# A change to a kernel

A Trainium2 kernel in Tile. Each change is traced through the code before it is run; then its result is given, and at the end why.

## The reference

~~~python
import numpy as np
import jax
import jax.numpy as jnp
def _softmax(x, axis=-1):
    return jax.nn.softmax(x, axis=axis)
def _gelu(x):
    return jax.nn.gelu(x, approximate=True)
def _silu(x):
    return jax.nn.silu(x)
def _sigmoid(x):
    return jax.nn.sigmoid(x)
def _layernorm(x, axis=-1, eps=1e-05):
    m = jnp.mean(x, axis=axis, keepdims=True)
    v = jnp.var(x, axis=axis, keepdims=True)
    return (x - m) / jnp.sqrt(v + eps)
def _scatter_add(tgt, idx, src, axis=0):
    return tgt.at[idx].add(src)
def _segment_sum(src, seg, n):
    return jax.ops.segment_sum(src, seg, n)
kernel_name = 'mk_cond_resid_d2_seqx_r2_4a87ed'
def setup_inputs(seed: int=0):
    np.random.seed(seed)
    _w = jnp.asarray
    def _rec_inputs():
        import jax
        import jax.numpy as jnp
        _rk = jax.random.key(seed)
        x = -0.000125 + 0.9999 * jax.random.normal(jax.random.fold_in(_rk, 1), (4, 1024, 512), jnp.float32)
        _lenS = 1024 - jax.random.randint(jax.random.fold_in(_rk, 7), (4,), 0, max(1, 1024 // 4) + 1, jnp.int32)
        _lenS2 = 1024 - jax.random.randint(jax.random.fold_in(_rk, 8), (4,), 0, max(1, 1024 // 4) + 1, jnp.int32)
        cond_1024 = 0.00513981 + 1.0024 * jax.random.normal(jax.random.fold_in(_rk, 11), (4, 512), jnp.float32)
        return (x, cond_1024)
    x, cond_1024 = _rec_inputs()
    def _L0_cond_setup():
        import jax, jax.numpy as jnp
        import numpy as np
        IN_FEATURES = 512
        OUT_FEATURES = 512
        BATCH = 32
        SEQ = 512
        EPS = 1e-08
        key = jax.random.key(seed)
        k1, k2, k3 = jax.random.split(key, 3)
        Efou = jax.random.normal(k1, (BATCH, SEQ, IN_FEATURES), dtype=jnp.float32)
        y = jax.random.normal(k2, (BATCH, IN_FEATURES), dtype=jnp.float32)
        weight = jax.random.normal(k3, (IN_FEATURES, OUT_FEATURES), dtype=jnp.float32)
        return {'Efou': Efou, 'y': y, 'weight': weight}
    _L0_cond_all = _L0_cond_setup()
    _L0_cond_in = {k: v for k, v in _L0_cond_all.items() if k in ('weight',)}
    del _L0_cond_all
    def _L1_cond_setup():
        import jax, jax.numpy as jnp
        import numpy as np
        D, HS, HE, E, K = (512, 1024, 512, 8, 2)
        B, T = (4, 512)
        N_SHARED = 1
        key = jax.random.key(seed)
        ks = jax.random.split(key, 9)
        g = lambda k, shape, s: jax.random.normal(k, shape, jnp.float32) * s
        return {'x': g(ks[0], (B, T, D), 1.0), 't_emb': g(ks[1], (B, D), 1.0), 'router_W': g(ks[2], (2 * D, E), 0.01), 'router_bias': jnp.zeros((E,), jnp.float32), 'w1': g(ks[3], (D, HS), 0.02), 'w3': g(ks[4], (D, HS), 0.02), 'w2': g(ks[5], (HS, D), 0.02), 'W1e': g(ks[6], (E, D, HE), 0.02), 'W2e': g(ks[7], (E, HE, D), 0.02)}
    _L1_cond_all = _L1_cond_setup()
    _L1_cond_in = {k: v for k, v in _L1_cond_all.items() if k in ('router_W', 'router_bias', 'w1', 'w3', 'w2', 'W1e', 'W2e')}
    del _L1_cond_all
    return {'x': x, 'cond_1024': cond_1024, 'L0_cond_weight': _L0_cond_in['weight'], 'L1_cond_router_W': _L1_cond_in['router_W'], 'L1_cond_router_bias': _L1_cond_in['router_bias'], 'L1_cond_w1': _L1_cond_in['w1'], 'L1_cond_w3': _L1_cond_in['w3'], 'L1_cond_w2': _L1_cond_in['w2'], 'L1_cond_W1e': _L1_cond_in['W1e'], 'L1_cond_W2e': _L1_cond_in['W2e']}
def reference(x, cond_1024, L0_cond_weight, L1_cond_router_W, L1_cond_router_bias, L1_cond_w1, L1_cond_w3, L1_cond_w2, L1_cond_W1e, L1_cond_W2e):
    import jax
    import jax.numpy as jnp
    def _L0_cond_ref(Efou, y, weight):
        import jax, jax.numpy as jnp
        import numpy as np
        IN_FEATURES = 512
        OUT_FEATURES = 512
        BATCH = 32
        SEQ = 512
        EPS = 1e-08
        scale = 1.0 / np.sqrt(np.float32(weight.shape[0]))
        ys = y * scale
        d = jax.lax.rsqrt(jnp.einsum('bi,io->bo', ys * ys, weight * weight) + EPS)
        out = jnp.einsum('bsi,io->bso', Efou * ys[:, None, :], weight) * d[:, None, :]
        return out
    def _L1_cond_ref(x, t_emb, router_W, router_bias, w1, w3, w2, W1e, W2e):
        import jax, jax.numpy as jnp
        import numpy as np
        D, HS, HE, E, K = (512, 1024, 512, 8, 2)
        B, T = (4, 512)
        N_SHARED = 1
        Bb, Tt, C = x.shape
        xf = x.reshape(-1, C)
        tf = jnp.broadcast_to(t_emb[:, None, :], (Bb, Tt, C)).reshape(-1, C)
        N = xf.shape[0]
        shared = jax.nn.silu(xf @ w1) * (xf @ w3) @ w2
        s = jax.nn.sigmoid((jnp.concatenate([xf, tf], axis=-1) @ router_W).astype(jnp.float32))
        sel_scores = s + router_bias
        _, topk_idx = jax.lax.top_k(sel_scores, K)
        s_sel = jnp.take_along_axis(s, topk_idx, axis=1)
        denom = s_sel.sum(axis=1, keepdims=True)
        gates = jnp.where(denom > 1e-09, s_sel / (denom + 1e-09), 1.0 / K).astype(x.dtype)
        combine = jnp.zeros((N, E), x.dtype).at[jnp.arange(N)[:, None], topk_idx].add(gates)
        h = jax.nn.gelu(jnp.einsum('nc,ech->enh', xf, W1e), approximate=False)
        y = jnp.einsum('enh,ehc->enc', h, W2e)
        routed = jnp.einsum('ne,enc->nc', combine, y)
        return ((shared + routed) / (N_SHARED + K)).reshape(Bb, Tt, C)
    x = x + _L0_cond_ref(x, cond_1024, L0_cond_weight)
    x = x + _L1_cond_ref(x, cond_1024, L1_cond_router_W, L1_cond_router_bias, L1_cond_w1, L1_cond_w3, L1_cond_w2, L1_cond_W1e, L1_cond_W2e)
    return x
_drawn_inputs = setup_inputs
def setup_inputs(seed=0):
    import zlib
    import numpy as np
    out = dict(_drawn_inputs(seed))
    spreads = {'L1_cond_router_bias': (0.0, 0.769)}
    factors = {'L1_cond_router_W': 19.985}
    for name, (base, spread) in spreads.items():
        noise = np.random.default_rng([zlib.crc32(name.encode()), seed]).standard_normal(out[name].shape)
        drawn = base * np.exp(spread * noise) if base else spread * noise
        out[name] = jnp.asarray(drawn.astype(out[name].dtype))
    for name, factor in factors.items():
        out[name] = (out[name] * factor).astype(out[name].dtype)
    return out
~~~

## The kernel

This version passes the check below. Parts that the changes do not touch are left out, as marked.

~~~python
import math
from contextlib import ExitStack
import concourse.bass as bass
import concourse.tile as tile
from concourse import mybir
from concourse._compat import with_exitstack
from concourse.bass import ds, ts
FP = mybir.dt.float32
I32 = mybir.dt.int32
U32 = mybir.dt.uint32
AF = mybir.ActivationFunctionType
ALU = mybir.AluOpType
AX = mybir.AxisListType
P = 128
Q = 32
TB = 512
GS = 256
# ... lines 18 to 20 left out
TAIL = 2
# ... lines 22 to 37 left out
):
    nc = tc.nc
    B, S, D = x.shape
    HS = w1.shape[1]
    E, _, HE = w1e.shape
    N = B * S
    KC = D // P
    NB = N // TB
    NS = TB // P
    NT = N // P
    BPB = S // TB
    HSC = HS // P
    HC = HE // P
    SUB = GS // P
    SEGS = GS // Q
    SURE = 2 * N // GS
    NSLOT = SURE + E - 1
    ROWS = NSLOT * GS
    LINES = ROWS // Q
    scale = 1.0 / math.sqrt(D)
    third = 1.0 / 3.0
    early = NB - TAIL
    x_f = x.rearrange("b s d -> (b s) d")
    out_f = out.rearrange("b s d -> (b s) d")
    ctx.enter_context(tc.manual_schedule())
    const = ctx.enter_context(tc.tile_pool(name="const", bufs=1))
    big_pool = ctx.enter_context(tc.tile_pool(name="big", bufs=1))
    keep = ctx.enter_context(tc.tile_pool(name="keep", bufs=1))
    shw = ctx.enter_context(tc.tile_pool(name="shw", bufs=1))
    dram = ctx.enter_context(tc.tile_pool(name="dram", bufs=1, space=bass.MemoryType.DRAM))
# ... lines 68 to 71 left out
    def bank_b(name):
        return ps_b.tile([P, TB], FP, tag="b", name=name)
    x1_d = dram.tile([N, D], FP, name="x1_d")
    ys_d = dram.tile([ROWS, D], FP, name="ys_d")
    base_d = dram.tile([early * TB, D], FP, name="base_d")
# ... lines 77 to 90 left out
    big = [big_pool.tile([P, KC, TB], FP, name=f"big{i}") for i in range(early)]
    PAIRS = early // 2
    idx = [const.tile([P, NT], I32, name=f"idx{i}") for i in range(2)]
    gate = [const.tile([P, NT], FP, name=f"gate{i}") for i in range(2)]
# ... lines 95 to 100 left out
    score = const.tile([P, NT, E], FP, name="score")
# ... lines 102 to 104 left out
    w2_sb = shw.tile([P, HSC, D], FP, name="w2_sb")
    SEG = TB // Q * P
    seg3 = shw.tile([P, 3 * SEG], FP, name="seg3")
    w0t = shw.tile([P, KC * D], FP, name="w0t")
    x1T6 = keep.tile([P, KC, TB], FP, name="x1T6")
    zeros = w0t[:, 3 * KC // 2 * TB // 2 :]
    lin_ctx = ctx.enter_context(ExitStack())
    lin0 = lin_ctx.enter_context(tc.tile_pool(name="lin0", bufs=1))
    late2 = lin_ctx.enter_context(tc.tile_pool(name="late2", bufs=2))
    lin = lin_ctx.enter_context(tc.tile_pool(name="lin", bufs=2))
    cond_sb = late2.tile([B, D], FP, tag="partial", name="cond_sb")
# ... lines 116 to 128 left out
    segs, xTs, x1T = {}, {}, {}
    HALF = TB // 2
    HU, KH, TH = HSC // 2, KC // 2, TB // 2
    def new_seg(blk):
        segs[blk] = seg3[:, ts((blk + 1) % 3, SEG)].rearrange("p (q c) -> p q c", c=P)
    def load_segments_part(eng, blk, lo, n, g):
        v = x_f[ds(blk * TB + lo, n)].rearrange("(q i) (g c) -> g i q c", i=Q, c=P)
        eng.dma_start(out=segs[blk][ts(g, Q), ds(lo // Q, n // Q)], in_=v[g])
    def load_x(eng, blk):
        new_seg(blk)
        for g in range(KC):
            load_segments_part(eng, blk, 0, TB, g)
    def load_w0(eng, g, lo, hi):
        v = w0.rearrange("(g k j) o -> g j k o", g=KC, k=KC)
        eng.dma_start(out=w0_sb[ts(g, Q), lo:hi, :], in_=v[g][:, lo:hi, :])
# ... lines 144 to 153 left out
    pz = bank_b("pz")
    for _ in range(WARM // 2):
# ... lines 156 to 158 left out
    nc.gpsimd.affine_select(
        out=ident4, in_=ident4, compare_op=ALU.not_equal, fill=1.0, base=0, pattern=[[-1, B]], channel_multiplier=1
# ... lines 161 to 164 left out
    for k in range(KC):
        nc.gpsimd.affine_select(
            out=fold[ts(k, Q)],
            in_=fold[ts(k, Q)],
            compare_op=ALU.not_equal,
            fill=1.0,
            base=0,
# ... lines 172 to 174 left out
    rows_to_features(nc.gpsimd, rw_sb, router_w[ds(D, D)])
    nc.gpsimd.memset(rw_pad, 0.0)
    rows_to_features(nc.gpsimd, rw_pad[:, :, :E], router_w[:D])
# ... lines 178 to 181 left out
    pc = bank_b("pc")
    for k in range(KC):
        nc.tensor.transpose(pc[:, ds(k * B, B)], cond_p[:, k], ident4)
    for _ in range(WARM - WARM // 2):
        nc.tensor.matmul(pz, lhsT=idle[:, :P], rhs=idle, start=True, stop=True)
    nc.vector.tensor_copy(condT, pc[:, : KC * B].rearrange("p (k b) -> p k b", b=B))
    nc.vector.tensor_scalar(ysT, condT, scale, None, ALU.mult)
    nc.vector.memset(ys2, 0.0)
    nc.vector.tensor_tensor(ys2[:, :, :B], ysT, ysT, ALU.mult)
    before = const.tile([P, P], FP, name="before")
    nc.gpsimd.memset(before, 0.0)
    nc.gpsimd.affine_select(
        out=before, in_=before, compare_op=ALU.is_ge, fill=1.0, base=0, pattern=[[-1, P]], channel_multiplier=1
    )
    falling = const.tile([P, NT, E], FP, name="falling")
    for e in range(E):
        nc.gpsimd.memset(falling[:, :, e : e + 1], float(E - e))
    steps = const.tile([P, NSLOT], FP, name="steps")
    nc.gpsimd.iota(steps, pattern=[[1, NSLOT]], base=0, channel_multiplier=0, allow_small_or_imprecise_dtypes=True)
    token = const.tile([P, NT], I32, name="token")
    nc.gpsimd.iota(token, pattern=[[P, NT]], base=0, channel_multiplier=1)
    part = const.tile([P, 1], FP, name="part")
    for g in range(KC):
        nc.gpsimd.memset(part[ts(g, Q)], float(g))
# ... lines 206 to 211 left out
    def modulate(wm, b, k):
        nc.vector.tensor_scalar(
# ... lines 214 to 217 left out
            ALU.mult,
        )
    def new_xT(blk):
        xTs[blk] = lin.tile([P, KC, TB], FP, tag="xT", name=f"xT{blk}")
    def turn_x(blk, k, lo=0, n=TB):
        nc.vector.transpose(xTs[blk][:, k, ds(lo, n)], segs[blk][:, ds(lo // Q, n // Q), ts(k, Q)])
    wms = {0: new_wm(0)}
    new_xT(0)
    for k in range(KC):
# ... lines 227 to 231 left out
        if k > 0:
            for g in range(KC):
# ... lines 234 to 236 left out
                else:
                    if g == 0:
                        new_seg(1)
                    load_segments_part(nc.scalar, 1, 0, TB, g)
    for k in range(KC):
        turn_x(0, k, HALF, HALF)
    for k in range(KC):
        nc.vector.tensor_tensor(
# ... lines 245 to 247 left out
            ALU.mult,
        )
    norm_part = late2.tile([P, TB], FP, tag="partial", name="norm_part")
    def norm_by_chunk():
        pn = bank_b("pn")
        for k in range(KC):
            nc.tensor.matmul(
                pn[ts(k, Q)],
# ... lines 256 to 262 left out
    def norm():
        pd = bank_b("pd")
        for oc in range(KC):
            nc.tensor.matmul(
                pd[:, ds(oc * B, B)], lhsT=norm_part[:, ts(oc, P)], rhs=fold[:, :B], start=True, stop=True
            )
        pt = bank_b("pt")
# ... lines 270 to 277 left out
        nc.vector.tensor_scalar(var, pd[:, : KC * B], EPS, None, ALU.add)
# ... lines 279 to 281 left out
        nc.vector.tensor_tensor(newt, dmod, dmod, ALU.mult)
        nc.vector.tensor_tensor(newt, newt, var, ALU.mult)
        nc.vector.tensor_scalar(newt, newt, -0.5, 1.5, ALU.mult, ALU.add)
        nc.vector.tensor_tensor(dmod, dmod, newt, ALU.mult)
        nc.vector.tensor_copy(t_logit, pt[:, : B * E].rearrange("p (b e) -> p b e", e=E))
    def residual(blk, oc, pa):
        b = blk // BPB
        nc.vector.scalar_tensor_tensor(
            x1T[blk][:, oc, :], pa, dmod[:, ds(oc * B + b, 1)], xTs[blk][:, oc, :], ALU.mult, ALU.add
        )
    def turn_back(blk, ks):
        if blk not in backs:
            backs[blk] = late2.tile([P, TB // Q, P], FP, tag="back", name=f"back{blk}")
        for k in ks:
            nc.vector.transpose(backs[blk][:, :, ts(k, Q)], x1T[blk][:, k, :])
        if ks[-1] == KC - 1:
            store_segments(nc.sync, x1_d[ts(blk, TB)], backs[blk])
    partial = {}
    def logits_by_chunk(blk):
        pq = bank_b(f"pq{blk}")
        for k in range(KC):
            nc.tensor.matmul(
                pq[ts(k, Q)],
# ... lines 305 to 310 left out
        partial[blk] = late2.tile([P, TB], FP, tag="partial", name=f"partial{blk}")
        nc.scalar.activation(partial[blk], pq, AF.Copy)
    prs = {}
    def fold_logits(blk, s):
        if s == 0:
            prs[blk] = bank_b(f"pr{blk}")
        nc.tensor.matmul(prs[blk][:, ds(s * E, E)], lhsT=partial[blk][:, ts(s, P)], rhs=fold, start=True, stop=True)
        if s == NS - 1:
            b = blk // BPB
            nc.vector.tensor_tensor(
                score[:, ts(blk, NS), :],
                prs[blk][:, : NS * E].rearrange("p (s e) -> p s e", e=E),
                t_logit[:, b : b + 1, :].to_broadcast([P, NS, E]),
                ALU.add,
            )
    LO, HI = slice(0, TH), slice(TH, TB)
    t_of = {}
    t_tiles = [w0t[:, : 3 * KH * TH]]
    def token_sums(blk):
# ... lines 330 to 332 left out
        t1, t2, t4 = (v[:, n] for n in range(3))
        sub = lambda o, i0, i1: nc.vector.tensor_tensor(o, i0, i1, ALU.subtract)
        sub(t1, b[:, k1, HI], b[:, k1, LO])
        sub(t2, b[:, k2, HI], t1)
        sub(b[:, k1, HI], b[:, k2, HI], b[:, k1, HI])
        sub(t4, b[:, k2, LO], t2)
        t_of[blk] = (t1, t2, b[:, k1, HI], t4)
    def s_views(i, u):
        n = KH * P
        return [seg3[:, ds(((u * 2 + i) * 3 + m) * n, n)].rearrange("p (k c) -> p k c", k=KH) for m in range(3)]
    def weight_sums(u, matrices=(0, 1)):
        for i in matrices:
            s1, s2, s4 = s_views(i, u)
            a11, a12, a21, a22 = (
                w13[i][:, k, ts(2 * u + m, P)] for m in range(2) for k in (slice(0, KH), slice(KH, KC))
            )
            nc.vector.tensor_tensor(s1, a21, a22, ALU.add)
            nc.vector.tensor_tensor(s2, s1, a11, ALU.subtract)
            nc.vector.tensor_tensor(a21, a11, a21, ALU.subtract)
            nc.vector.tensor_tensor(s4, a12, s2, ALU.subtract)
    backs = {}
    for blk in range(NB):
        b = blk // BPB
        if blk < early:
            x1T[blk] = big[blk]
        elif blk == early:
            x1T[blk] = x1T6
        else:
            x1T[blk] = lin0.tile([P, KC, TB], FP, tag="w0sq", name=f"x1T{blk}")
        pas = [bank_a(f"pl{blk}_{oc}") for oc in range(KC)]
        if 2 < blk + 2 < NB:
            load_x(nc.sync, blk + 2)
        def product(oc, k, lo=0, n=TB):
            nc.tensor.matmul(
                pas[oc][:, ds(lo, n)],
                lhsT=wms[b][:, k, oc, :],
                rhs=xTs[blk][:, k, ds(lo, n)],
# ... lines 370 to 385 left out
        elif blk + 1 < NB:
# ... lines 387 to 406 left out
                turn_back(blk, [oc])
        if blk == 1:
            rows_to_features(nc.sync, w13[0], w1)
        if blk == 2:
            rows_to_features(nc.sync, w13[1], w3)
        if blk == 4:
            nc.sync.dma_start(out=w2_sb, in_=w2.rearrange("(k p) d -> p k d", p=P))
        if blk == early - 1:
            weight_sums(0)
        if blk == early:
            token_sums(0)
    def wide(v):
# ... lines 419 to 429 stand in the diff
        later["h"] = [work.tile([P, 2 * TB], FP, name=f"h{i}") for i in range(2)]
        rt = rt_ctx.enter_context(tc.tile_pool(name="rt", bufs=1))
        for name in ("sel", "hit", "one", "two"):
            later[name] = rt.tile([P, NT, E], FP, name=name)
        for name in ("picked", "run"):
            later[name] = rt.tile([P, E, NT], FP, name=name)
        for name in ("top", "den", "live", "half"):
            later[name] = rt.tile([P, NT], FP, name=name)
        for name in ("cnt", "shift", "ns", "upto"):
            later[name] = rt.tile([P, E], FP, name=name)
        later["last"] = rt.tile([P, E + 1], FP, name="last")
        later["full"] = rt.tile([P, E, N // GS], FP, name="full")
        later["edge"] = rt.tile([P, N // GS], FP, name="edge")
        later["own"] = rt.tile([P, NSLOT, E], FP, name="own")
        later["ownf"] = rt.tile([P, NSLOT], FP, name="ownf")
        later["high"] = [rt.tile([P, NT], I32, name=f"high{i}") for i in range(2)]
        later["low"] = [rt.tile([P, NT], I32, name=f"low{i}") for i in range(2)]
# ... lines 447 to 450 left out
    def pick(onehot):
# ... lines 452 to 454 left out
        nc.vector.tensor_tensor(hit, hit, falling, ALU.mult)
        nc.vector.tensor_reduce(top, hit, AX.X, ALU.max)
        nc.vector.tensor_tensor(onehot, falling, wide(top), ALU.is_equal)
    def pick_first():
        nc.vector.tensor_tensor(later["sel"], score, bias_sb.unsqueeze(1).to_broadcast([P, NT, E]), ALU.add)
        pick(later["one"])
    def pick_second():
        one, two, sel = later["one"], later["two"], later["sel"]
        nc.vector.scalar_tensor_tensor(sel, one, LOWEST, sel, ALU.mult, ALU.add)
        pick(two)
    def count():
        one, two, picked, run, last, cnt = (later[n] for n in ("one", "two", "picked", "run", "last", "cnt"))
        nc.vector.tensor_tensor(picked.rearrange("p e t -> p t e"), one, two, ALU.add)
        nc.vector.tensor_tensor_scan(
            run.rearrange("p e t -> p (e t)"), ones, picked.rearrange("p e t -> p (e t)"), 0.0, ALU.mult, ALU.add
        )
        nc.vector.memset(last[:, 0:1], 0.0)
        nc.vector.tensor_copy(last[:, 1:].unsqueeze(2), run[:, :, NT - 1 : NT])
        nc.vector.tensor_tensor(cnt, last[:, 1:], last[:, :E], ALU.subtract)
    def across():
# ... lines 475 to 477 left out
        nc.tensor.matmul(pp[:, ds(E, E)], lhsT=ones[:, :P], rhs=later["cnt"], start=True, stop=True)
    def slots_of_experts():
        pp, cnt, shift, last, edge, full, ns, upto, own, ownf = (
            later[n] for n in ("pp", "cnt", "shift", "last", "edge", "full", "ns", "upto", "own", "ownf")
        )
        nc.vector.tensor_tensor(shift, pp[:, :E], last[:, :E], ALU.subtract)
        nc.vector.tensor_copy(cnt, pp[:, ds(E, E)])
        nc.vector.tensor_scalar(edge, steps[:, : N // GS], float(GS), None, ALU.mult)
        nc.vector.tensor_tensor(
            full,
            cnt.unsqueeze(2).to_broadcast([P, E, N // GS]),
            edge.unsqueeze(1).to_broadcast([P, E, N // GS]),
            ALU.is_gt,
        )
        nc.vector.tensor_reduce(ns, full, AX.X, ALU.add)
        nc.vector.tensor_tensor_scan(upto, ones[:, :E], ns, 0.0, ALU.mult, ALU.add)
# ... lines 494 to 499 left out
        nc.vector.tensor_reduce(ownf, own, AX.X, ALU.add)
        nc.vector.tensor_scalar(owner, ownf[0:1, :], float(E - 1), None, ALU.min)
        nc.vector.tensor_scalar(spare, upto[0:1, E - 1 : E], float(SURE), None, ALU.subtract)
    def positions():
# ... lines 504 to 506 left out
        nc.vector.tensor_tensor(upto, upto, ns, ALU.subtract)
        nc.vector.scalar_tensor_tensor(shift, upto, float(GS), shift, ALU.mult, ALU.add)
        nc.vector.tensor_tensor(run, run, picked, ALU.subtract)
        nc.vector.tensor_tensor(run, run, shift.unsqueeze(2).to_broadcast([P, E, NT]), ALU.add)
        for onehot, i in ((later["one"], 0), (later["two"], 1)):
            nc.vector.tensor_tensor(hit, onehot, run.rearrange("p e t -> p t e"), ALU.mult)
            nc.vector.tensor_reduce(top, hit, AX.X, ALU.add)
# ... lines 514 to 518 left out
    def gates():
        hit, den, live, top, half = (later[n] for n in ("hit", "den", "live", "top", "half"))
        for onehot, g in ((later["one"], gate[0]), (later["two"], gate[1])):
            nc.vector.tensor_tensor(hit, onehot, score, ALU.mult)
            nc.vector.tensor_reduce(g, hit, AX.X, ALU.add)
        nc.vector.tensor_tensor(den, gate[0], gate[1], ALU.add)
        nc.vector.tensor_scalar(live, den, DENOM_MIN, None, ALU.is_gt)
        nc.vector.tensor_scalar(den, den, DENOM_MIN, None, ALU.add)
        nc.vector.reciprocal(top, den)
        nc.vector.tensor_tensor(top, top, live, ALU.mult)
        nc.vector.tensor_scalar(half, live, -0.5, 0.5, ALU.mult, ALU.add)
        for g in gate:
            nc.vector.tensor_tensor(g, g, top, ALU.mult)
            nc.vector.tensor_tensor(g, g, half, ALU.add)
            nc.vector.tensor_scalar(g, g, third, None, ALU.mult)
# ... lines 534 to 536 left out
    def scatter(first, n):
        part_ = slice(first, first + n)
        for i in range(2):
            nc.vector.scalar_tensor_tensor(
# ... lines 541 to 544 left out
                ALU.mult,
                ALU.add,
            )
        for t in range(first, first + n):
            for i in range(2):
# ... lines 550 to 554 left out
                    bounds_check=ROWS - 1,
                )
                for other in scatters:
                    tc.declare_no_dep(ins.ins, other.ins, reason="positions are distinct")
                scatters.append(ins)
    def read_tokens():
        raw = later["toks_raw"]
        v = tok_d.rearrange("(i l) o -> i (l o)", i=Q)
        for g in range(KC):
            nc.sync.dma_start(out=raw[ts(g, Q)], in_=v)
    def segment_index(lo, hi):
        nc.vector.tensor_scalar(toks[:, lo:hi], later["toks_raw"][:, lo:hi], float(KC), part, ALU.mult, ALU.add)
    pumps, passed = {}, []
# ... lines 568 to 580 stand in the diff
            self.blk, self.u = blk, u
            self.seven = False
        def product(self, out, i, n, start):
            blk, u = self.blk, self.u
            b = x1T[blk]
            k1, k2 = slice(0, KH), slice(KH, KC)
            c1, c2 = ts(2 * u, P), ts(2 * u + 1, P)
            w = w13[i]
            if n == 1:
                lhs, rhs = w[:, k1, c1], b[:, k1, LO]
            elif n == 2:
                lhs, rhs = w[:, k2, c1], b[:, k2, LO]
            else:
                t1, t2, t3, t4 = t_of[blk]
                s1, s2, s4 = s_views(i, u)
                lhs, rhs = {
                    3: (s4, b[:, k2, HI]),
                    4: (w[:, k2, c2], t4),
                    5: (s1, t1),
                    6: (s2, t2),
                    7: (w[:, k1, c2], t3),
                }[n]
            for k in range(KH):
                nc.tensor.matmul(
# ... lines 605 to 609 left out
                    skip_group_check=not start,
                )
        def begin(self):
            blk, u = self.blk, self.u
            self.chain = [bank_a(f"ch{i}_{blk}_{u}") for i in range(2)]
            self.other = [bank_a(f"ot{i}_{blk}_{u}") for i in range(2)]
            for i in range(2):
                self.product(self.chain[i][:, LO], i, 1, True)
            for i in range(2):
                self.product(self.other[i][:, LO], i, 2, True)
        def sevens(self):
            for i in range(2):
                self.product(self.other[i][:, HI], i, 7, True)
            self.seven = True
        def evict(self, m, cols):
            for c, p in zip(self.c, self.chain):
                nc.scalar.activation(c[:, m, cols], p[:, LO], AF.Copy)
        def add(self, half, m, cols):
            for c, p in zip(self.c, self.other):
                nc.vector.tensor_tensor(c[:, m, cols], p[:, half], c[:, m, cols], ALU.add)
# ... lines 630 to 635 stand in the diff
                if not self.seven:
                    self.product(self.other[i][:, HI], i, 7, True)
# ... lines 638 to 670 stand in the diff
                self.py[blk] = [bank_b(f"ps{blk}_{s}") for s in range(NS)]
            for s in range(NS):
                nc.tensor.matmul(
                    self.py[blk][s],
                    lhsT=self.h[:, m, ts(s, P)],
                    rhs=w2_sb[:, hc, :],
# ... lines 677 to 696 stand in the diff
        va = w1e.rearrange("e (g k j) h -> e g j k h", g=KC, k=KC, j=Q)
        for g in range(KC):
            nc.sync.dma_start(out=weights[j][0][ts(g, Q)], in_=va[ds(ev, 1), g][0])
    def fetch_second(j):
        ev = expert(j)
        nc.sync.dma_start(out=weights[j][1], in_=w2e.rearrange("e (k p) d -> e p k d", p=P)[ds(ev, 1)][0])
    def fetch_weights(j):
        fetch_first(j)
        fetch_second(j)
    def gather_early(j, lo, n):
        segment_index(j * SEGS + lo, j * SEGS + lo + n)
        gather_rows(j, lo, n)
    def gather_rows(j, lo=0, n=SEGS):
# ... lines 710 to 720 left out
    def turn_rows(j):
        xg[j] = later["xg"][j % 2]
        for k in range(KC):
            nc.vector.transpose(xg[j][:, k, :], rows[j][:, :, ts(k, Q)])
    class Slot:
# ... lines 726 to 730 left out
        def stage1(self, c):
            j = self.j
            per = TB // GS
            i = c % per
            if i == 0:
                self.ph = ps_a.tile([P, per, GS], FP, tag="a", name=f"ph{j}_{c}")
            for k in range(KC):
                nc.tensor.matmul(
                    self.ph[:, i],
                    lhsT=weights[j][0][:, k, ts(c, P)],
                    rhs=xg[j][:, k, :],
                    start=(k == 0),
                    stop=(k == KC - 1),
                )
# ... lines 745 to 751 stand in the diff
                turn_rows(self.j + 1)
            if self.j + 3 < self.end:
                gather_rows(self.j + 3)
            self.blocks()
            self.row_sum()
            parts[1]()
            self.stage1(2)
            parts[2]()
            self.weight_sums()
            self.stage1(3)
            parts[3]()
            if self.j + 3 < self.end:
                fetch_first(self.j + 3)
            task(2 * self.at)
            task(2 * self.at + 1)
        def blocks(self):
            k1, k2 = slice(0, HC // 2), slice(HC // 2, HC)
            t1, t2 = slice(0, P), slice(P, GS)
            h, w = self.h, weights[self.j][1]
            self.a11, self.a12, self.a21, self.a22 = h[:, k1, t1], h[:, k2, t1], h[:, k1, t2], h[:, k2, t2]
            self.b11, self.b12, self.b21, self.b22 = w[:, k1, LO], w[:, k1, HI], w[:, k2, LO], w[:, k2, HI]
            g = later["g"].rearrange("p (n k t) -> p n k t", k=HC // 2, t=P)
            self.s1, self.s2, self.s4, self.s3 = (g[:, n] for n in range(4))
            v = t_tiles[0].rearrange("p (n k t) -> p n k t", n=3, k=HC // 2)
            self.t1, self.t2, self.t4 = (v[:, n] for n in range(3))
        def row_sum(self):
            nc.vector.tensor_tensor(self.s3, self.a11, self.a21, ALU.subtract)
        def weight_sums(self):
            nc.vector.tensor_tensor(self.t1, self.b12, self.b11, ALU.subtract)
            nc.vector.tensor_tensor(self.t2, self.b22, self.t1, ALU.subtract)
            nc.vector.tensor_tensor(self.b12, self.b22, self.b12, ALU.subtract)
        def other_sums(self):
            nc.vector.tensor_tensor(self.t4, self.b21, self.t2, ALU.subtract)
            nc.vector.tensor_tensor(self.s1, self.a21, self.a22, ALU.add)
            nc.vector.tensor_tensor(self.s2, self.s1, self.a11, ALU.subtract)
            nc.vector.tensor_tensor(self.s4, self.a12, self.s2, ALU.subtract)
        def product(self, out, a, b, start):
            for k in range(HC // 2):
                nc.tensor.matmul(
                    out,
                    lhsT=a[:, k, :],
                    rhs=b[:, k, :],
                    start=start and k == 0,
                    stop=k == HC // 2 - 1,
                    skip_group_check=not start,
                )
        def evict(self, r, cols):
            nc.scalar.activation(self.r[r][:, cols], self.chain[:, LO], AF.Copy)
# ... lines 800 to 809 stand in the diff
            self.evict(0, LO)
            self.product(self.other[:, LO], self.a12, self.b21, True)
            self.product(self.other[:, HI], self.s3, self.b12, True)
            self.add(0, LO, LO)
        def part1(self):
            self.product(self.chain[:, LO], self.s2, self.t2, False)
            self.evict(1, LO)
        def part2(self):
            self.product(self.chain[:, LO], self.s1, self.t1, False)
            self.evict(1, HI)
            self.add(1, HI, HI)
        def part3(self):
            j = self.j
            self.product(self.chain[:, LO], self.s4, self.b22, False)
# ... lines 824 to 838 stand in the diff
            at = later["addr"][i][:, t : t + 1]
            nc.vector.tensor_copy(at, idx[i][:, t : t + 1])
            nc.gpsimd.indirect_dma_start(
                out=picks[t][i],
                out_offset=None,
                in_=ys_d,
                in_offset=bass.IndirectOffsetOnAxis(ap=at.bitcast(U32), axis=0),
                bounds_check=ROWS - 1,
# ... lines 847 to 855 stand in the diff
        xg0 = slot.tile([P, KC, GS], FP, name="xg0")
        xg1 = t_tiles[1][:, : KC * GS].rearrange("p (k t) -> p k t", k=KC)
        later["xg"] = [xg0, xg1]
        later["segs"] = slot.tile([P, 3 * SEGS, P], FP, name="xsegs")
        later["xseg"] = [later["segs"][:, ts(i, SEGS), :] for i in range(3)]
# ... lines 861 to 870 stand in the diff
    units += [Shared(blk, u) for blk in range(early, NB) for u in range(HU)]
    for i, unit in enumerate(units):
        unit.at = i
    tasks = {i: [] for i in range(2 * len(units))}
    def run_tasks(i):
        for task in tasks[i]:
            task()
    def clear_rows(i):
        nc.scalar.dma_start(out=ys_d[ds(SURE * GS + i * P, P)], in_=zeros)
    for u, work in (
        (6 * HU + 2, [lambda: nc.vector.memset(zeros, 0.0)]),
        (2, [sigmoid, pick_first]),
        (3, [pick_second, count]),
# ... lines 884 to 897 stand in the diff
        tasks[u] += work
    for u in range(1, HU):
        for i in range(2):
            tasks[2 * u - 2 + i].append(lambda u=u, i=i: weight_sums(u, (i,)))
    for i in range((NSLOT - SURE) * SUB):
        tasks[6 * HU + 4 + i].append(lambda i=i: clear_rows(i))
    for i in range(6):
        tasks[6 * HU + 4 + 2 * i].append(lambda i=i: gather_early(i // 2, i % 2 * SEGS // 2, SEGS // 2))
    for i in range(NT // 2):
# ... lines 907 to 919 stand in the diff
    logits_by_chunk(NB - 1)
    units[0].sevens()
    for s in range(NS):
        fold_logits(NB - 1, s)
    open_pools()
    prev = None
    for u, unit in enumerate(units):
        if u == late:
            for n in tc.Switch(later["spare"], E):
                prev.end = SURE + n
                last = prev
                for j in range(SURE, SURE + n):
                    slot = Slot(j)
                    slot.at, slot.end = prev.at + 1 + j - SURE, SURE + n
# ... lines 934 to 952 stand in the diff
    "L0_cond_weight",
    "L1_cond_router_W",
    "L1_cond_router_bias",
    "L1_cond_w1",
    "L1_cond_w3",
    "L1_cond_w2",
    "L1_cond_W1e",
    "L1_cond_W2e",
]
_OUTS = [((4, 1024, 512), "float32")]
def kernel(**inputs):
    import numpy as _np
# ... lines 965 to 970 left out
    for name in _INS:
        a = _np.ascontiguousarray(inputs[name])
        arrays[f"in_{name}_dram"] = a
        args.append(nc.dram_tensor(f"in_{name}_dram", a.shape, _mybir.dt.from_np(a.dtype), kind="ExternalInput").ap())
    for i, (shape, dtype) in enumerate(_OUTS):
        dt = _mybir.dt.from_np(_np.dtype(dtype))
        args.append(nc.dram_tensor(f"out_{i}_dram", shape, dt, kind="ExternalOutput").ap())
# ... lines 978 to 982 left out
~~~

## The check

Each version is built for the chip and then run in the instruction-level simulator with its race detector on. The run must end, and the outputs must be finite and agree with the reference within bounds. A version can fail by a data race, a semaphore race, a deadlock, NaN or inf, wrong values, a read of memory that it has not written, or a refusal by the build. The simulator fills memory that was never written with NaN and refuses most reads of bytes that still belong to an earlier tile. Tile gives a tile its slot at its first write; tiles of one tag take their slots in the order in which the code first writes them, while other ready work may be reordered; a deadlock over slots is found when the kernel is built. The race detector takes semaphore waits and drains, with what follows from them, as order. Queue order serves between TensorE's matmuls and transposes, except in the row-tile case below; on another engine it does not order a compute instruction's write after an earlier compute instruction's read, whatever the distance. It also counts as data races, when nothing orders them, two engines on one PSUM bank and 32-partition quadrant, reads included; two matmuls from different row tiles of one tiling mode into one bank and quadrant; and two Pool instructions in which different Q7 cores both read or both write the same 16 partitions, the cores being counted from each operand's start partition. A wait on an engine's compute instruction covers its earlier compute instructions. Most reads of SBUF or PSUM bytes last written under another tensor's name are refused, padding included.

## Change 1, to the kernel above

~~~diff
--- before.py
+++ after.py
@@ -419,11 +419,16 @@
         return v.unsqueeze(2).to_broadcast([P, NT, E])
     later = {}
     rt_ctx = ctx.enter_context(ExitStack())
-    def row_tile(name):
-        return later["row"].tile([P, D], FP, tag="row", name=name)
+    def pair_tile(name):
+        return later["row"].tile([P, 2, D], FP, tag="row", name=name)
     def open_pools():
         lin_ctx.close()
-        later["row"] = ctx.enter_context(tc.tile_pool(name="row", bufs=15))
+        later["row"] = ctx.enter_context(tc.tile_pool(name="row", bufs=6))
+        sums = ctx.enter_context(tc.tile_pool(name="sums", bufs=1))
+        hs = sums.tile([P, 3 * TH], FP, name="hs")
+        more = sums.tile([P, 3 * TH], FP, name="more")
+        later["hs"] = [hs[:, ts(n, TH)] for n in range(3)]
+        later["more"] = [more[:, ts(n, TH)] for n in range(3)] + [falling.rearrange("p t e -> p (t e)")]
         work = ctx.enter_context(tc.tile_pool(name="work", bufs=1))
         t_tiles.append(work.tile([P, 3 * KH * TH], FP, name="t1"))
         later["g"] = work.tile([P, 2 * TB], FP, name="g")
@@ -568,13 +573,32 @@
     def pump():
         if not passed:
             return
-        for work in pumps.get(passed[0], []):
-            work()
+        for works in pumps.get(passed[0], ()):
+            for work in works:
+                work()
         passed[0] += 1
-    held = {}
-    def fetch_row(t, rows_d):
-        held[t] = row_tile(f"row{t}")
-        nc.sync.dma_start(out=held[t], in_=rows_d[ts(t, P)])
+    held, base = {}, {}
+    def as_pair(rows_d, first):
+        return rows_d[ds(first, 2 * P)].rearrange("(s p) d -> p s d", p=P)
+    def fetch_pairs(blk, tiles=None):
+        base[blk] = tiles or [pair_tile(f"base{blk}_{m}") for m in range(2)]
+        for m, r in enumerate(base[blk]):
+            nc.sync.dma_start(out=r, in_=as_pair(x1_d, blk * TB + m * TH))
+    out_map = {}
+    def out_tiles(u):
+        return out_map[u]
+    def out_sums(u, home):
+        tiles = [home.rearrange("p k (n d) -> p (k n) d", d=TH)[:, n] for n in range(8)] + later["more"]
+        t1, t2, t4 = out_map[u] = tiles[3 * u : 3 * u + 3]
+        b1, b2 = w2_sb[:, 2 * u, :], w2_sb[:, 2 * u + 1, :]
+        b11, b12, b21, b22 = b1[:, LO], b1[:, HI], b2[:, LO], b2[:, HI]
+        if u not in summed:
+            nc.vector.tensor_tensor(b12, b22, b12, ALU.subtract)
+            summed.add(u)
+        nc.vector.tensor_tensor(t2, b12, b11, ALU.add)
+        nc.vector.tensor_tensor(t1, b22, t2, ALU.subtract)
+        nc.vector.tensor_tensor(t4, b21, t2, ALU.subtract)
+    summed = set()
     class Shared:
         py = {}
         def __init__(self, blk, u):
@@ -630,6 +654,8 @@
         def rest(self, prev, task):
             g, h = self.c = [t.rearrange("p (m t) -> p m t", m=2) for t in (later["g"], later["h"][self.at % 2])]
             self.h = h
+            none = (lambda: None, lambda: None)
+            parts = prev.parts() if prev is not None else [none] * 4
             self.evict(0, LO)
             for i in range(2):
                 self.product(self.chain[i][:, LO], i, 6, False)
@@ -638,33 +664,90 @@
             self.add(LO, 0, LO)
             pump()
             self.evict(1, LO)
+            mm, drain = parts[0]
+            mm()
+            drain()
             for i in range(2):
                 self.product(self.chain[i][:, LO], i, 5, False)
             self.evict(1, HI)
-            if prev is not None:
-                prev.second(0)
+            mm, drain = parts[1]
+            mm()
             self.add(HI, 1, HI)
+            drain()
             pump()
             for i in range(2):
                 self.product(self.chain[i][:, LO], i, 3, False)
             nc.scalar.activation(g[:, 0, HI], self.chain[0][:, LO], AF.Silu)
             nc.scalar.activation(g[:, 0, LO], g[:, 0, LO], AF.Silu)
+            mm, drain = parts[2]
+            mm()
             nc.vector.tensor_tensor(h[:, 0, HI], g[:, 0, HI], self.chain[1][:, LO], ALU.mult)
             nc.vector.tensor_tensor(h[:, 0, LO], g[:, 0, LO], h[:, 0, LO], ALU.mult)
+            drain()
             task(2 * self.at)
             pump()
-            if prev is not None:
-                prev.second(1)
             for i in range(2):
                 self.product(self.other[i][:, HI], i, 4, False)
+            mm, drain = parts[3]
+            mm()
             self.add(HI, 1, LO)
             nc.scalar.activation(g[:, 1, :], g[:, 1, :], AF.Silu)
+            drain()
             nc.vector.tensor_tensor(h[:, 1, :], g[:, 1, :], h[:, 1, :], ALU.mult)
+            if self.blk > 0:
+                self.hidden_sums()
             task(2 * self.at + 1)
             pump()
+        def hidden_sums(self):
+            s1, s2, s4 = later["hs"]
+            h = self.h
+            a11, a12, a21, a22 = h[:, 0, LO], h[:, 1, LO], h[:, 0, HI], h[:, 1, HI]
+            nc.vector.tensor_tensor(s1, a21, a22, ALU.add)
+            nc.vector.tensor_tensor(s2, s1, a11, ALU.subtract)
+            nc.vector.tensor_tensor(a21, a11, a21, ALU.subtract)
+            nc.vector.tensor_tensor(s4, a12, s2, ALU.subtract)
         def parts(self):
-            return [lambda: self.second(0), lambda: None, lambda: self.second(1), lambda: None]
-        def second(self, m):
+            if self.blk == 0:
+                none = lambda: None
+                return [(none, none), (lambda: self.plain(0), none), (lambda: self.plain(1), none), (none, none)]
+            return [(lambda i=i: self.seconds(i), lambda i=i: self.drain(i)) for i in range(4)]
+        def seconds(self, part):
+            blk, u, h = self.blk, self.u, self.h
+            if part == 0:
+                self.bank2 = [bank_b(f"s{n}_{blk}_{u}").rearrange("p (s d) -> p s d", s=2) for n in "abc"]
+            chain, two, seven = self.bank2
+            a11, a12, a21, a22 = h[:, 0, LO], h[:, 1, LO], h[:, 0, HI], h[:, 1, HI]
+            b1, b2 = w2_sb[:, 2 * u, :], w2_sb[:, 2 * u + 1, :]
+            s1, s2, s4 = later["hs"]
+            t1, t2, t4 = out_tiles(u)
+            for out, a, b, start in (
+                [(chain, a11, b1[:, LO], True), (two, a12, b2[:, LO], True)],
+                [(seven, a21, b1[:, HI], True), (chain, s2, t2, False)],
+                [(chain, s1, t1, False)],
+                [(chain, s4, b2[:, HI], False), (seven, a22, t4, False)],
+            )[part]:
+                for s in range(2):
+                    nc.tensor.matmul(
+                        out[:, s], lhsT=a[:, ts(s, P)], rhs=b, start=start, stop=True, skip_group_check=not start
+                    )
+        def drain(self, part):
+            blk = self.blk
+            chain, two, seven = self.bank2
+            for bank, m, half in (
+                [(chain, 0, LO), (two, 0, LO)],
+                [(seven, 1, HI), (chain, 1, LO)],
+                [(chain, 1, HI)],
+                [(chain, 0, HI), (seven, 1, LO)],
+            )[part]:
+                r = base[blk][m][:, :, half]
+                nc.vector.scalar_tensor_tensor(r, bank, third, r, ALU.mult, ALU.add)
+            if part == 3 and self.u == HU - 1:
+                self.store()
+        def store(self):
+            blk = self.blk
+            for m, r in enumerate(base[blk]):
+                nc.sync.dma_start(out=as_pair(base_d if blk < early else out_f, blk * TB + m * TH), in_=r)
+        def plain(self, m):
             blk, u = self.blk, self.u
             hc = 2 * u + m
             if hc == 0:
@@ -677,20 +760,14 @@
                     start=(hc == 0),
                     stop=(hc == HSC - 1),
                 )
-            if blk < early and HSC - 1 > hc >= HSC - 1 - NS:
-                fetch_row(blk * NS + hc - (HSC - 1 - NS), x1_d)
             if hc == HSC - 1:
                 for s in range(NS):
-                    t = blk * NS + s
-                    r = held.pop(t)
+                    r = base[blk][s // 2][:, s % 2]
                     nc.vector.scalar_tensor_tensor(r, self.py[blk][s], third, r, ALU.mult, ALU.add)
-                    if blk < early:
-                        nc.scalar.dma_start(out=base_d[ts(t, P)], in_=r)
-                    else:
-                        nc.sync.dma_start(out=out_f[ts(t, P)], in_=r)
+                self.store()
     weights, rows, xg = {}, {}, {}
     def expert(j):
-        weights[j] = (big[j % PAIRS * 2], big[j % PAIRS * 2 + 1])
+        weights[j] = ((big[2], big[3]), (big[4], big[5]), (big[1], big[0]))[j % PAIRS]
         return nc.values_load(owner[0:1, j : j + 1], engines=[mybir.EngineType.SP], min_val=0, max_val=E - 1)
     def fetch_first(j):
         ev = expert(j)
@@ -745,7 +822,7 @@
             if i == per - 1:
                 nc.scalar.activation(self.h[:, ds(c - i, per), :], self.ph, AF.Gelu)
         def rest(self, prev, task):
-            parts = prev.parts()
+            parts = [lambda mm=mm, drain=drain: (mm(), drain()) for mm, drain in prev.parts()]
             parts[0]()
             self.stage1(1)
             if self.j + 1 < self.end:
@@ -800,10 +877,11 @@
         def add(self, r, cols, half):
             nc.vector.tensor_tensor(self.r[r][:, cols], self.other[:, half], self.r[r][:, cols], ALU.add)
         def parts(self):
-            return [self.part0, self.part1, self.part2, self.part3]
+            return [(part, lambda: None) for part in (self.part0, self.part1, self.part2, self.part3)]
         def part0(self):
             j = self.j
-            self.r = [row_tile(f"yr{j}_{s}") for s in range(SUB)]
+            self.pair = pair_tile(f"yr{j}")
+            self.r = [self.pair[:, s] for s in range(SUB)]
             self.chain, self.other = bank_b(f"yc{j}"), bank_b(f"yo{j}")
             self.other_sums()
             self.product(self.chain[:, LO], self.a11, self.b11, True)
@@ -824,15 +902,19 @@
             self.evict(0, HI)
             self.product(self.other[:, HI], self.a22, self.t4, False)
             self.add(1, LO, HI)
-            for s in range(SUB):
-                nc.scalar.dma_start(out=ys_d[ds(j * GS + s * P, P)], in_=self.r[s])
+            nc.scalar.dma_start(out=as_pair(ys_d, j * GS), in_=self.pair)
             if j + 3 < self.end:
                 fetch_second(j + 3)
     picks = {}
     order = []
     def gather_picks(t):
-        fetch_row(t, base_d if t < early * NS else x1_d)
-        spot = len(order) % 10 * 2
+        if t < early * NS and t % 2 == 0:
+            pair = pair_tile(f"sum{t}")
+            nc.sync.dma_start(out=pair, in_=as_pair(base_d, t * P))
+            held[t // 2] = pair
+        elif t >= early * NS:
+            held[t // 2] = base[t // NS][t % NS // 2]
+        spot = len(order) % 8 * 2
         order.append(t)
         picks[t] = [big[1 + (spot + i) // KC][:, (spot + i) % KC, :] for i in range(2)]
         for i in range(2):
@@ -847,9 +929,10 @@
             )
     def add_picks(t):
         for i, y in enumerate(picks.pop(t)):
-            nc.vector.scalar_tensor_tensor(held[t], y, gate[i][:, t : t + 1], held[t], ALU.mult, ALU.add)
-        if t < early * NS:
-            nc.sync.dma_start(out=out_f[ts(t, P)], in_=held.pop(t))
+            r = held[t // 2][:, t % 2]
+            nc.vector.scalar_tensor_tensor(r, y, gate[i][:, t : t + 1], r, ALU.mult, ALU.add)
+        if t < early * NS and t % 2 == 1:
+            nc.sync.dma_start(out=as_pair(out_f, (t - 1) * P), in_=held.pop(t // 2))
     def open_slot_pools():
         rt_ctx.close()
         slot = ctx.enter_context(tc.tile_pool(name="slot", bufs=1))
@@ -861,10 +944,13 @@
     last_blk = NB - 1
     def reload_last():
         load_segments(nc.sync, later["segs"][:, : TB // Q, :], x1_d[ts(last_blk, TB)])
+    def spare_pair(i):
+        return later["segs"].rearrange("p q c -> p (q c)")[:, ts(i, 2 * D)].rearrange("p (s d) -> p s d", s=2)
     def turn_last():
         x1T[last_blk] = big[0]
         for k in range(KC):
             nc.vector.transpose(big[0][:, k, :], later["segs"][:, : TB // Q, ts(k, Q)])
+        fetch_pairs(last_blk, [spare_pair(m) for m in range(2)])
     units = [Shared(blk, u) for blk in range(early) for u in range(HU)]
     units += [Slot(j) for j in range(SURE)]
     late = len(units)
@@ -884,14 +970,17 @@
         (5, [across, slots_of_experts]),
         (6, [positions, halves]),
         (7, [gates, load_spare]),
-        (6 * HU, [lambda: fetch_weights(0)]),
+        (8 * HU + 1, [lambda: fetch_weights(0)]),
         (6 * HU + 2, [read_tokens]),
         (6 * HU + 4, [open_slot_pools]),
         (10 * HU + 3, [lambda: segment_index(3 * SEGS, LINES)]),
-        (8 * HU + 2, [lambda: fetch_weights(1)]),
+        (10 * HU + 1, [lambda: fetch_first(1)]),
+        (10 * HU + 4, [lambda: fetch_first(2)]),
         (10 * HU + 4, [lambda: turn_rows(0)]),
-        (2 * early * HU, [lambda: fetch_weights(2)]),
-        (2 * late, [reload_last]),
+        (2 * early * HU, [lambda: fetch_second(1), lambda: fetch_second(2)]),
+        (2 * late, [reload_last, lambda: out_sums(0, big[5])]),
+        (2 * late + 1, [lambda: out_sums(1, big[5])]),
+        (2 * late + 3, [lambda: out_sums(2, big[5])]),
         (2 * late + 2, [turn_last]),
         (2 * late + 5, [lambda: token_sums(last_blk)]),
     ):
@@ -907,13 +996,17 @@
         tasks[7 + i].append(lambda i=i: scatter(2 * i, 2))
     for blk in range(1, early):
         tasks[2 * blk * HU - 3].append(lambda blk=blk: token_sums(blk))
+    for blk in range(early):
+        tasks[2 * blk * HU].append(lambda blk=blk: fetch_pairs(blk))
+    for u in range(HU):
+        tasks[2 * HU + 2 * u].append(lambda u=u: out_sums(u, big[0]))
     mine = list(range(early * NS))
-    mine = [early * NS + i for i in range(NS)] + mine[: len(mine) // 2] + list(range(NT - NS, NT)) + mine[len(mine) // 2 :]
+    mine = [early * NS + i for i in range(NS)] + mine[:-NS] + list(range(NT - NS, NT)) + mine[-NS:]
     points = 4 * TAIL * HU
     for i, t in enumerate(mine):
         p = i * (points - 7) // len(mine)
-        pumps.setdefault(p, []).append(lambda t=t: gather_picks(t))
-        pumps.setdefault(p + 6, []).insert(0, lambda t=t: add_picks(t))
+        pumps.setdefault(p, ([], []))[1].append(lambda t=t: gather_picks(t))
+        pumps.setdefault(p + 6, ([], []))[0].append(lambda t=t: add_picks(t))
     for s in range(NS):
         fold_logits(NB - 2, s)
     units[0].begin()
@@ -934,19 +1027,22 @@
                     slot.begin()
                     slot.rest(last, lambda i: None)
                     last = slot
-                for part in last.parts():
-                    part()
+                for mm, drain in last.parts():
+                    mm()
+                    drain()
             prev = None
         if u > 0:
             unit.begin()
         if u == late:
             passed.append(0)
+            fetch_pairs(early, [spare_pair(2), pair_tile("base1")])
             token_sums(early)
             unit.sevens()
         unit.rest(prev, run_tasks)
         prev = unit
-    prev.second(0)
-    prev.second(1)
+    for mm, drain in prev.parts():
+        mm()
+        drain()
 _INS = [
     "x",
     "cond_1024",
~~~

### Trace

1. Hunks in order.
   - `pair_tile` replaces `row_tile`: tag "row", [P, 2, 512], 6 buffers. A new pool holds `hs` and `more`, and `falling` is lent as a tile.
   - `pump` runs two lists. `fetch_pairs` and `as_pair` move pairs of row tiles; `out_sums` writes into big[0] or big[5], `more`, and `w2_sb`.
   - `Shared.rest` takes (mm, drain) parts. `hidden_sums`, `seconds`, `drain`, `store` and `plain` are new, using three "b" banks per unit.
   - `expert` remaps `big` to weights. `Slot.rest` and `Slot.parts` are wrapped, and `yr` becomes one pair with one DMA.
   - `gather_picks` uses 8 spots and `add_picks` works on pairs. `spare_pair` lies in `xsegs`.
   - The task table, the order of `mine`, and the final drain calls change.

2. Constants: N=4096, NB=8, early=6, NS=4, HU=4, SURE=32. Units 0..23 are Shared, 24..55 are Slots, late=56, and 56..63 are Shared. Space: 15 row tiles of 2 KiB were 30 KiB. Now 6 of 4 KiB are 24 KiB and `hs` plus `more` are 6 KiB, so growth is nil.

3. Are the `out_sums` tiles written before use? Task 8+2u runs in unit 4+u. `seconds` for unit 4 (blk 1, u=0) runs in unit 5, after task 8. Tiles 3u..3u+2 come from eight 256-column pieces of big[0], three of `more`, and `falling` (32*8 = 256 columns). `falling` is overwritten at task 14, while `pick` ran at tasks 2 and 3. Block 0 finished reading big[0] in unit 3. `w2_sb` row 2u is altered at task 8+2u; `plain(1)` for unit 3 runs in unit 4 before task 8. This order closes it.

4. Algebra of `out_sums`: b12 becomes b22-b12, t2 = b22-b12+b11, t1 = b12-b11, t4 = b21-t2. The later call for home big[5] skips the first subtraction through `summed`. u=3 keeps tiles 9..11, all outside `big`. The values are right.

5. Weights: j%3 gives (2,3), (4,5), (1,0). `fetch_weights(0)` at task 33 is in unit 16, when blocks 2 and 3 are over. `fetch_first(1)` at 41 takes big[4] in unit 20, after block 4. `fetch_second(1)` and `fetch_second(2)` at 48 take big[5] and big[0] in unit 24, after that rest has run all parts of unit 23, and so after unit 22, the last reader of the sums in big[0]. Slot 1 reads big[5] in unit 25. Closed.

6. Picks: p = i*25//32, added at p+6, adds first within a pump. Six consecutive p values hold at most 8 entries, which is the spot count. Eight consecutive entries touch at most 5 pairs, and `base1` makes 6, the buffer count. The oldest pair's `nc.sync.dma_start` store precedes the load that needs its slot. Tiles 28..31 are gathered at p=18..21, in unit 60 or later, and `fetch_pairs(last_blk, ...)` ran at task 114 in unit 57. `spare_pair(2)` covers columns 2048..3071, while the reload covers 0..2047. Closed.

7. `hidden_sums` has one buffer `hs`. Unit 4 writes it at its end, unit 5's parts 1 to 3 read it, and unit 5 rewrites it after part 3. h alternates by `self.at % 2`. The program order gives dependencies that are tracked. Closed.

8. Operands: `drain` reads one PSUM tensor, `bank`, with an SBUF r of [P, 2, 256]; the output is SBUF, legal for VectorE. The lhsT slice is [P, 128], rhs is [P, 256], and the output is 128 partitions by 256 columns. Shapes agree.

9. The banks in `seconds`: `bank_b(...)` is [P, 512] fp32, 2048 bytes, one whole bank, viewed as s=2, d=256. Does the chain accumulate in both halves? Unit 4, part 0, chain entry: `(chain, a11, b1[:, LO], True)` with `for s in range(2)` and `start=start`.
   - s=0, start=True: columns 0..255 hold M1, bits set on columns 0..255 in all four quadrants.
   - s=1, start=True: this is a matmul into the same 2 KiB bank and the same quadrants. The Trainium skill's PSUM page says that a first matmul's flag clears the bits of the whole bank in the quadrants written, not only of its own columns. So the bits of columns 0..255 go clear, their data stays, and columns 256..511 are set.
   - `drain(0)` reads both halves of M1, which is still correct, and changes no bit.
   - Part 1: `(chain, s2, t2, False)`. At s=0 the bits are clear, so the matmul overwrites: columns 0..255 hold s2*t2 alone. At s=1 the bits are set, so it adds: M1 + s2*t2.

10. Does something restore the bits or seed the data? The intervening `two` and `seven` matmuls go to other banks. VectorE reads do not affect bits. `skip_group_check=not start` only silences a check. Nothing restores M1 in half s=0.

11. Consequence through the parts: `drain(1)` adds chain to m=1, LO with M1 missing in s=0. Part 2 adds s1*t1 to both halves, so m=1, HI also lacks M1 in s=0. Part 3 adds s4*b22, so m=0, HI lacks it too. In `seven`, part 1 starts s=0 then s=1 with `a21, b1[:, HI]`; part 3's `(seven, a22, t4, False)` overwrites s=0, losing nothing from m=1, HI's already drained value but dropping M7 from m=1, LO. `two` has no later accumulation and is right.

12. Contrast with the older products. `Shared.product` starts `other[:, LO]`, then `other[:, HI]`, and accumulates only into HI, the half started last; `chain` uses LO only. `Slot.part0` has the same order. `stage1` ends each half's k loop before the next half starts. None of those accumulates into a half after its neighbour's start, so their success gives the new pattern no cover.

13. Middle and last trips: unit 13 (blk 3, u=1) and unit 63 (blk 7, u=3) repeat this, with fresh starts in each bank. Every block from 1 to 7 is affected in every u, in s=0 of each pair, that is, half of the tokens. M1 is a product over 128 hidden features, and its loss changes the shared branch by its own order of size. The numbers stay finite, since the overwritten results are ordinary products.

14. Ranking: places 3 to 8 show no unordered access or missing slot. The bit clearing is in fixed TensorE program order, so it occurs on every schedule. The lines defining `ps_b` are left out, but bank_b's [P, TB] shape fixes both halves in one bank. The forecast is a completed run with finite but wrong outputs for blocks 1 to 7.

Verdict before the run: it gives wrong values (chance of passing: 7 in 100).

### Result

The version gave wrong values.

~~~text
output 0 (4, 1024, 512): relative error 2.146e-02 (under 2e-2 is asked for); farthest at (1, 325, 242): 0.9512120485305786 for 1.369578242301941
~~~

## Trying a fix

Steps 9 to 11 hold. Row 325 of batch 1 is block 2, m=1, s=0, and column 242 is in LO: the quarter that loses both M1 and M7. A repair can set the start flag once per bank, so half s=0 keeps its bits.

~~~diff
--- before.py
+++ after.py
@@ -729,5 +729,10 @@
                 for s in range(2):
                     nc.tensor.matmul(
-                        out[:, s], lhsT=a[:, ts(s, P)], rhs=b, start=start, stop=True, skip_group_check=not start
+                        out[:, s],
+                        lhsT=a[:, ts(s, P)],
+                        rhs=b,
+                        start=start and s == 0,
+                        stop=True,
+                        skip_group_check=not (start and s == 0),
                     )
         def drain(self, part):
~~~

The s=0 matmul clears the whole bank's bits and sets those of its own columns. The s=1 matmul then overwrites clear columns and sets them, so every later product adds in both halves of `chain` and `seven`. No tile, bank or instruction is added. The group check is skipped for s=1, as it already is for accumulating products. A hidden numeric slip is the remaining risk, but the small error fits the lost products alone. Chance of passing: 92 in 100.

The patched version passed the check.

The pass confirms steps 9 to 11 and the patch. It cures the fault: each bank's group now has one starting matmul, and M1 and M7 keep accumulating in half s=0. Nothing is given up, neither an overlap nor a part of the change, and no wait is added. The products that step 12 lists need no mending. The patched version was not run on a chip.

## Why change 1 failed

The deciding rule is on the Trainium skill's PSUM page: a starting matmul clears the written bits of the whole 2 KiB bank in the quadrants it writes, but not the data. A later matmul without start overwrites where the bit is clear. Before the change, `plain`'s work was done by `second`, with one group per bank over all 512 columns. On a chip the sums would be wrong, with no error.

The trace in hindsight. Step 9 decided it, and steps 10 and 11 carried it to the output quarters. The patched version's pass bears out, for the simulator and these inputs, the pick spots, the `big` remapping, `hs` and the sums in big[0] and big[5] of steps 3 to 7. Step 14 named one left-out spot, the definition of `ps_b`; the printed shape [P, TB] of `bank_b` suffices.

To carry over. When a change puts two accumulation groups into different columns of one PSUM bank and quadrant, list the starting matmuls in issue order. A later start is safe there once every earlier group has issued its last product. While an earlier group still has products to add, a later start clears its bits, and on a chip, as in this run, the next of them overwrites; then keep only the first start, for example, or give each group its own bank.
